# A change to a kernel

A Trainium2 kernel in raw Bass. Each change is traced through the code before it is run; then its result is given, and at the end why.

## The reference

~~~python
import numpy as np
import jax
import jax.numpy as jnp
def _softmax(x, axis=-1):
    return jax.nn.softmax(x, axis=axis)
def _gelu(x):
    return jax.nn.gelu(x, approximate=True)
def _silu(x):
    return jax.nn.silu(x)
def _sigmoid(x):
    return jax.nn.sigmoid(x)
def _layernorm(x, axis=-1, eps=1e-05):
    m = jnp.mean(x, axis=axis, keepdims=True)
    v = jnp.var(x, axis=axis, keepdims=True)
    return (x - m) / jnp.sqrt(v + eps)
def _scatter_add(tgt, idx, src, axis=0):
    return tgt.at[idx].add(src)
def _segment_sum(src, seg, n):
    return jax.ops.segment_sum(src, seg, n)
kernel_name = 'mk_seq_postln_d1_jaxref_r8_a02440'
def setup_inputs(seed: int=0):
    np.random.seed(seed)
    _w = jnp.asarray
    def _L0_attn_setup():
        import jax, jax.numpy as jnp
        import numpy as np
        import math
        D_MODEL = 128
        NUM_HEADS = 16
        D_HEAD = D_MODEL // NUM_HEADS
        N_FREQ = D_HEAD // 2 + 1
        COMPRESSION_RATIO = 0.5
        def _spectral_filter(t, mask):
            tf = jnp.fft.rfft(t, axis=-1)
            tf = tf * mask
            return jnp.fft.irfft(tf, n=t.shape[-1], axis=-1).astype(t.dtype)
        key = jax.random.key(seed)
        k_x, k_qkv, k_out, k_b, k_m = jax.random.split(key, 5)
        B, S = (2, 256)
        x = jax.random.normal(k_x, (B, S, D_MODEL), dtype=jnp.float32)
        w_qkv = jax.random.normal(k_qkv, (D_MODEL, 3 * D_MODEL), dtype=jnp.float32) / math.sqrt(D_MODEL)
        w_out = jax.random.normal(k_out, (D_MODEL, D_MODEL), dtype=jnp.float32) / math.sqrt(D_MODEL)
        b_out = jax.random.normal(k_b, (D_MODEL,), dtype=jnp.float32) * 0.01
        init_logit = math.log(COMPRESSION_RATIO / (1.0 - COMPRESSION_RATIO))
        mask_logits = init_logit + 0.1 * jax.random.normal(k_m, (N_FREQ,), dtype=jnp.float32)
        return {'x': x, 'w_qkv': w_qkv, 'w_out': w_out, 'b_out': b_out, 'mask_logits': mask_logits}
    _L0_attn_in = _L0_attn_setup()
    def _L0_ffn_setup():
        import jax, jax.numpy as jnp
        import numpy as np
        B, S, D, F, E = (2, 256, 128, 512, 8)
        LN_EPS = 1e-05
        def _layer_norm(x, gamma, beta):
            mu = jnp.mean(x, axis=-1, keepdims=True)
            var = jnp.mean(jnp.square(x - mu), axis=-1, keepdims=True)
            return (x - mu) * jax.lax.rsqrt(var + LN_EPS) * gamma + beta
        key = jax.random.key(seed)
        ks = jax.random.split(key, 8)
        def xavier(k, shape):
            fan_in, fan_out = (shape[-1], shape[-2])
            a = jnp.sqrt(6.0 / (fan_in + fan_out))
            return jax.random.uniform(k, shape, jnp.float32, -a, a)
        return {'tgt': jax.random.normal(ks[0], (B, S, D), jnp.float32), 'Wr': xavier(ks[1], (E, D)), 'br': jnp.zeros((E,), jnp.float32), 'W1': xavier(ks[2], (E, F, D)), 'b1': jnp.zeros((E, F), jnp.float32), 'W2': xavier(ks[3], (E, D, F)), 'b2': jnp.zeros((E, D), jnp.float32), 'gamma': jnp.ones((D,), jnp.float32), 'beta': jnp.zeros((D,), jnp.float32)}
    _L0_ffn_in = _L0_ffn_setup()
    _d = {'L0_attn_x': _L0_attn_in['x'], 'L0_attn_w_qkv': _L0_attn_in['w_qkv'], 'L0_attn_w_out': _L0_attn_in['w_out'], 'L0_attn_b_out': _L0_attn_in['b_out'], 'L0_attn_mask_logits': _L0_attn_in['mask_logits'], 'L0_ffn_Wr': _L0_ffn_in['Wr'], 'L0_ffn_br': _L0_ffn_in['br'], 'L0_ffn_W1': _L0_ffn_in['W1'], 'L0_ffn_b1': _L0_ffn_in['b1'], 'L0_ffn_W2': _L0_ffn_in['W2'], 'L0_ffn_b2': _L0_ffn_in['b2'], 'L0_ffn_gamma': _L0_ffn_in['gamma'], 'L0_ffn_beta': _L0_ffn_in['beta']}
    _x0 = _d['L0_attn_x']
    _d['L0_attn_x'] = jax.random.normal(jax.random.fold_in(jax.random.key(seed), 1), (8, 512, 128), dtype=_x0.dtype)
    del _x0
    return _d
def reference(L0_attn_x, L0_attn_w_qkv, L0_attn_w_out, L0_attn_b_out, L0_attn_mask_logits, L0_ffn_Wr, L0_ffn_br, L0_ffn_W1, L0_ffn_b1, L0_ffn_W2, L0_ffn_b2, L0_ffn_gamma, L0_ffn_beta):
    def _L0_attn_ref(x, w_qkv, w_out, b_out, mask_logits):
        import jax, jax.numpy as jnp
        import numpy as np
        import math
        D_MODEL = 128
        NUM_HEADS = 16
        D_HEAD = D_MODEL // NUM_HEADS
        N_FREQ = D_HEAD // 2 + 1
        COMPRESSION_RATIO = 0.5
        def _spectral_filter(t, mask):
            tf = jnp.fft.rfft(t, axis=-1)
            tf = tf * mask
            return jnp.fft.irfft(tf, n=t.shape[-1], axis=-1).astype(t.dtype)
        B, S, D = x.shape
        H, dh = (NUM_HEADS, D_HEAD)
        qkv = x @ w_qkv
        q, k, v = jnp.split(qkv, 3, axis=-1)
        to_heads = lambda t: t.reshape(B, S, H, dh).transpose(0, 2, 1, 3)
        q, k, v = (to_heads(q), to_heads(k), to_heads(v))
        mask = jax.nn.sigmoid(mask_logits)
        q = _spectral_filter(q, mask)
        k = _spectral_filter(k, mask)
        scores = jnp.einsum('bhqd,bhkd->bhqk', q, k) / math.sqrt(dh)
        attn = jax.nn.softmax(scores, axis=-1)
        out = jnp.einsum('bhqk,bhkd->bhqd', attn, v)
        out = out.transpose(0, 2, 1, 3).reshape(B, S, D)
        return out @ w_out + b_out
    def _L0_ffn_ref(tgt, Wr, br, W1, b1, W2, b2, gamma, beta):
        import jax, jax.numpy as jnp
        import numpy as np
        B, S, D, F, E = (2, 256, 128, 512, 8)
        LN_EPS = 1e-05
        def _layer_norm(x, gamma, beta):
            mu = jnp.mean(x, axis=-1, keepdims=True)
            var = jnp.mean(jnp.square(x - mu), axis=-1, keepdims=True)
            return (x - mu) * jax.lax.rsqrt(var + LN_EPS) * gamma + beta
        logits = jnp.einsum('bsd,ed->bse', tgt, Wr) + br
        top_v, top_i = jax.lax.top_k(logits, 2)
        top_w = jax.nn.softmax(top_v, axis=-1)
        n_exp = logits.shape[-1]
        router_w = jnp.sum(jax.nn.one_hot(top_i, n_exp, dtype=top_w.dtype) * top_w[..., None], axis=-2)
        h = jnp.einsum('bsd,efd->bsef', tgt, W1) + b1
        h = jax.nn.relu(h)
        o = jnp.einsum('bsef,edf->bsed', h, W2) + b2
        tgt2 = jnp.einsum('bsed,bse->bsd', o, router_w)
        return _layer_norm(tgt + tgt2, gamma, beta)
    x = L0_attn_x
    x = _layernorm(x + _L0_attn_ref(x, L0_attn_w_qkv, L0_attn_w_out, L0_attn_b_out, L0_attn_mask_logits), axis=-1)
    x = _layernorm(x + _L0_ffn_ref(x, L0_ffn_Wr, L0_ffn_br, L0_ffn_W1, L0_ffn_b1, L0_ffn_W2, L0_ffn_b2, L0_ffn_gamma, L0_ffn_beta), axis=-1)
    return x
_drawn_inputs = setup_inputs
def setup_inputs(seed=0):
    import zlib
    import numpy as np
    out = dict(_drawn_inputs(seed))
    spreads = {'L0_ffn_br': (0.0, 0.1),
     'L0_ffn_b1': (0.0, 0.1),
     'L0_ffn_b2': (0.0, 0.1),
     'L0_ffn_gamma': (1.0, 0.2),
     'L0_ffn_beta': (0.0, 0.1)}
    factors = {'L0_attn_b_out': 3.32, 'L0_attn_mask_logits': 23.25}
    for name, (base, spread) in spreads.items():
        noise = np.random.default_rng([zlib.crc32(name.encode()), seed]).standard_normal(out[name].shape)
        drawn = base * np.exp(spread * noise) if base else spread * noise
        out[name] = jnp.asarray(drawn.astype(out[name].dtype))
    for name, factor in factors.items():
        out[name] = (out[name] * factor).astype(out[name].dtype)
    return out
~~~

## The kernel

This version passes the check below. Parts that the changes do not touch are left out, as marked.

~~~python
from contextlib import ExitStack
import numpy as np
import concourse.bass as bass
from concourse import mybir
from concourse.alu_op_type import AluOpType as ALU
ACT = mybir.ActivationFunctionType
F32 = mybir.dt.float32
F32R = mybir.dt.float32r
BF16 = mybir.dt.bfloat16
I32 = mybir.dt.int32
U32 = mybir.dt.uint32
X = mybir.AxisListType.X
NB = 8
# ... lines 14 to 16 left out
HS = 32
STEPS = HS * NB
LAG = 15
T_XIN, T_Q, T_K, T_FIRST, T_HALF, T_V, T_MX = -40, -36, -34, -25, 4, 13, 11
T_PV = LAG + 3
T_OE = T_PV + 7
# ... lines 23 to 25 left out
T_RANK, T_SEND = 78, 80
# ... lines 27 to 48 stand in the diff
    def wait_ge(self, sem, n):
        if n > self.passed.get(id(sem), 0):
            self.engine.wait_ge(sem, n)
            self.passed[id(sem)] = n
def batch_at(G, offset):
    b, rest = divmod(G - offset, HS)
    return b if rest == 0 and 0 <= b < NB else None
def group_at(G, offset):
# ... lines 57 to 63 stand in the diff
    return u if 0 <= u < STEPS else None
TICKS = range(T_XIN, G_END)
def ring_order():
    uses = []
    for G in TICKS:
# ... lines 69 to 71 left out
        for name, at in (("q", T_Q), ("k", T_K), ("v", T_V)):
# ... lines 73 to 76 left out
        for half in range(2):
# ... lines 78 to 81 left out
        if tile_at(G, T_XT) is not None:
            uses.append(("x", tile_at(G, T_XT)))
        if tile_at(G, T_ZT) is not None:
# ... lines 85 to 91 stand in the diff
                  basis, center, ident_c, tri_c, base_c, table_c, betaT, out):
    with ExitStack() as ctx:
        def sb(name, shape, dt=F32):
            return ctx.enter_context(nc.sbuf_tensor(name, shape, dt))
        def psum(name, shape):
            return ctx.enter_context(nc.psum_tensor(name, shape, F32))
        def sem(name):
            return ctx.enter_context(nc.semaphore(name))
        def sems(name, n):
            return [sem(f"{name}{i}") for i in range(n)]
        def dram(name, shape, dt=F32):
# ... lines 103 to 109 stand in the diff
        d_fill, d_fb, d_send = sem("d_fill"), sems("d_fb", 4), sems("d_send", 2)
        d_w, d_xb, d_yd = sems("d_w", WB), sems("d_xb", XB), sems("d_yd", ZB)
        d_yc, d_fin = sems("d_yc", 12), sems("d_fin", 4)
        s_ones, s_eps, s_idr, s_tri, s_zero, s_sig, s_cm, s_fold, s_set, s_whi, s_wlo = (
            sem(f"s_{n}") for n in ("ones", "eps", "idr", "tri", "zero", "sig", "cm", "fold", "set", "whi", "wlo"))
# ... lines 115 to 119 left out
        s_qhi, s_vs, s_qt, s_mhi, s_mlo, s_rec, s_xtb, s_on, s_r = (
            sem(f"s_{n}") for n in ("qhi", "vs", "qt", "mhi", "mlo", "rec", "xtb", "on", "r"))
        s_bn, s_mv, s_rs, s_x1, s_lg, s_top, s_idx, s_idf, s_one, s_gap, s_gexp, s_den, s_wa = (
            sem(f"s_{n}") for n in ("bn", "mv", "rs", "x1", "lg", "top", "idx", "idf", "one", "gap",
                                    "gexp", "den", "wa"))
        s_oh, s_pos, s_base, s_tab, s_nil = sem("s_oh"), sem("s_pos"), sem("s_base"), sem("s_tab"), sem("s_nil")
# ... lines 126 to 134 stand in the diff
        ident = sb("ident", [128, 128])
        CW = sb("CW", [128, 136])
# ... lines 137 to 141 left out
        ga, be = sb("ga", [128, 128]), sb("be", [128, 128])
        brs = sb("brs", [128, 8])
        ml = sb("ml", [128, 8])
        epsb = sb("epsb", [128, 1])
# ... lines 146 to 158 stand in the diff
        xTs = [sb(f"xTs{i}", [128, 512]) for i in range(4)]
# ... lines 160 to 163 left out
        M = [sb(f"M{i}", [128, 4, 128], F32R) for i in range(2)]
# ... lines 165 to 179 left out
        m01 = [sb(f"m01{i}", [128, 40], BF16) for i in range(2)]
# ... lines 181 to 199 stand in the diff
        yc = [pf[:, 1024 * i:1024 * i + 1024].rearrange("p (c t d) -> p c t d", c=2, t=4) for i in range(3)]
        F = [pf[:, 3072 + 512 * i:3072 + 512 * i + 512].rearrange("p (t d) -> p t d", t=4) for i in range(4)]
        bs = Oe[:].rearrange("p a b -> p (a b)")
        wqk_t, cm = Oc[:, 0:256], Oc[:, 256:384]
# ... lines 204 to 213 stand in the diff
            return ap.unsqueeze(2).to_broadcast([128, 4, 8])
        def over_t(ap, n, t=4):
            return ap.unsqueeze(1).to_broadcast([128, t, n])
        freed_by = {"t": s_exp, "q": s_qc, "k": s_qc, "v": s_vs, "mx": s_qt, "out": s_r, "rank": s_base,
                    "x": s_xl, "z": s_z}
# ... lines 219 to 224 left out
        def bank(name, n):
            return psT[PLACE[name, n] % 3]
        def head_v(b, kt, h):
            return Vp[b % 2][:, 256 * kt + 16 * h:256 * kt + 16 * h + 32]
# ... lines 229 to 235 stand in the diff
            sp.dma_start(wqk_t, wqkvT).then_inc(d_first, 16)
# ... lines 237 to 255 left out
            row, expert = [None] * ALL_TILES, None
            for G in TICKS:
# ... lines 258 to 262 left out
                for w, at in ((0, T_Q + 2), (1, T_K + 2)):
# ... lines 264 to 274 left out
                    hi, lo = qhi[:, w, :], qlo[:, w, :]
                    for r, s in ((0, hi), (1, lo if w else hi), (2, hi if w else lo)):
                        sp.dma_start(qk_dram[i][r, :, w, :], s.bitcast(F32)).then_inc(d_qw[i], 16)
                for half, at in ((0, T_FIRST), (1, T_HALF)):
# ... lines 279 to 287 left out
                    c = slice(2048 * half, 2048 * half + 2048)
                    for j in range(4):
                        sp.dma_start(QK[i][32 * j:32 * j + 24].rearrange("p g w q -> p (g w q)")[:, c].bitcast(F32),
                                     rows_of[j, :, c]).then_inc((d_q0, d_q1)[half][i], 16)
# ... lines 292 to 308 stand in the diff
                    k = GROUP_OF[b]
                    r0 = 512 * (b - GROUPS[k][0])
                    dst = xs[k][0:8 * REGION[k], :].rearrange("(e w) c -> e w c", e=8)[:, r0:r0 + 512, :]
                    sp.dma_start(dst.rearrange("e (p r) c -> p e (r c)", r=4),
                                 fill[:].unsqueeze(1).to_broadcast([128, 8, 512])
# ... lines 314 to 341 left out
                if i is not None:
                    k = 0 if i < TILES[0] else 1
                    n = i - k * TILES[0]
                    if n == 0:
                        o.wait_ge(s_tab, 2 * (k + 1))
                        lo, hi = GROUPS[k]
                        for c in range(2):
                            o.wait_ge(d_send[c], 64 * hi)
                        o.wait_ge(d_fill, 32)
                        for b in range(lo, hi):
# ... lines 352 to 376 stand in the diff
                    sp.dma_start(out_v[b], F[b % 4]).then_inc(d_fin[b % 4], 16)
            for i in range(4):
                o.wait_ge(d_fin[i], 16 * NB // 4)
        def tensor_program():
# ... lines 381 to 392 left out
            for G in TICKS:
# ... lines 394 to 422 left out
                if u is not None:
                    slot, half = divmod(u, 2)
# ... lines 425 to 431 left out
                    for j in range(4):
                        mm = pe.matmul(psO[32 * j:32 * j + 32, c], head_v(b, kt, 4 * g + j),
# ... lines 434 to 445 left out
                if b is not None:
                    o.wait_ge(d_v, 16)
                    ps = take("v", b)
                    for t in range(4):
                        mm = pe.matmul(ps[:, 128 * t:128 * t + 128], xTs[b % 4][:, 128 * t:128 * t + 128], wvs[:],
# ... lines 451 to 453 left out
                if n is not None:
# ... lines 455 to 460 left out
                    for t in range(4):
                        mm = pe.matmul(ps[:, 128 * t:128 * t + 128], M[n % 2][:, t, :], identR[:], start=False,
                                       stop=t == 3)
                    mm.then_inc(p_mx, 1)
                for half in range(2):
                    b = batch_at(G, T_OUT + half)
                    if b is not None:
# ... lines 468 to 470 left out
                        for t in range(2):
                            c = slice(256 * half + 128 * t, 256 * half + 128 * t + 128)
                            pe.matmul(ps[:, 136 * t:136 * t + 136], On[:, c], woX[:], start=True, stop=False)
                            mm = pe.matmul(ps[:, 136 * t:136 * t + 136], xTb[:, c], CW[:], start=False, stop=True)
                        mm.then_inc(p_out, 1)
                b = batch_at(G, T_RANK)
                if b is not None:
# ... lines 478 to 481 left out
                    for s in range(1, 5):
                        mm = pe.matmul(ps[:, 8 * s:40], ones[:], m01[b % 2][:, 0:40 - 8 * s], start=False, stop=s == 4)
                    mm.then_inc(p_rank, 1)
                i = tile_at(G, T_XT)
                if i is not None:
# ... lines 487 to 528 stand in the diff
            o = Once(act)
            o.wait_ge(d_first, 48)
            act.activation(ml[:, 0:5], ml[:, 0:5], ACT.Exp, scale=-1.0).then_inc(s_sig, 1)
            o.wait_ge(s_fold, 2)
            act.mul(wqk[:, 0, :], psS[0][:, 0, 0:128], float(SCALE)).then_inc(s_set, 1)
            act.copy(wqk[:, 1, :], psS[0][:, 0, 128:256]).then_inc(s_set, 1)
            for G in TICKS:
# ... lines 536 to 593 left out
                i = tile_at(G, T_XT)
                if i is not None:
                    o.wait_ge(p_x, i + 1)
                    if i < 2:
# ... lines 598 to 626 stand in the diff
                        o.wait_ge(s_eps, 1)
# ... lines 628 to 636 stand in the diff
            dve.memset(On[:], 0.0).then_inc(s_zero, 1)
# ... lines 638 to 651 left out
            for G in TICKS:
# ... lines 653 to 738 left out
                for k in range(2):
                    if G == HS * (GROUPS[k][1] - 1) + T_TABLE:
                        table(o, k)
# ... lines 742 to 751 stand in the diff
                    o.wait_ge(s_hh, n + 1)
                    dve.tensor_tensor(hL[n % 4], hF[n % 3], hH[n % 4], ALU.subtract).then_inc(s_hl, 1)
                for b in final_at(G, "sum"):
                    f, y = F[b % 4], yc[b % 3]
                    o.wait_ge(s_x1b, b + 1)
# ... lines 757 to 777 left out
                    else:
                        for t in range(4):
                            first(t)
                            second(t, 2 * t + 1)
# ... lines 782 to 813 stand in the diff
                for b in final_at(G, "rs1"):
                    o.wait_ge(s_sd[1], b + 1)
                    if b:
# ... lines 817 to 827 stand in the diff
                o.wait_ge(s_tcount, before + n)
            cnt = tsum[:, 3, 0:8]
            o.wait_ge(s_base, 2 + hi - 1)
            dve.tensor_tensor(cnt, base[:, k, :], base0[:, k, :], ALU.subtract).then_inc(s_tcount, 1)
            done(1)
            dve.tensor_tensor(tcmp[:, 0:8, 0:most], cnt.unsqueeze(2).to_broadcast([128, 8, most]),
                              thr[:, 0:most].unsqueeze(1).to_broadcast([128, 8, most]), ALU.is_gt).then_inc(s_tcount, 1)
# ... lines 835 to 860 stand in the diff
            o = Once(pool)
# ... lines 862 to 872 left out
            for G in TICKS:
                n = group_at(G, T_MX - 2)
                if n is not None:
# ... lines 876 to 879 left out
                        o.wait_ge(p_mx, n - 1)
# ... lines 881 to 886 stand in the diff
                    pool.tensor_copy(tri[:], Dr[:, 0:128]).then_inc(s_tri, 1)
                for w, at in ((0, T_Q + 1), (1, T_K + 1)):
                    b = batch_at(G, at)
# ... lines 890 to 896 left out
                if (G - 3) % 8 == 0 and 0 <= e < 8:
# ... lines 898 to 900 left out
                    raw, hi = rw[:, e % 2, 512 * k:512 * k + 512], W[e % WB][:, 1024 * k:1024 * k + 512]
# ... lines 902 to 951 left out
                for n in range(8):
                    b = batch_at(G, T_SEND + n)
                    if b is not None:
# ... lines 955 to 959 left out
                        pool.indirect_dma_start(
                            xs[k], bass.IndirectOffsetOnAxis(posi[:, b, c, q:q + 1], 0),
                            X1[:, b, q, :], None).then_inc(d_send[b % 2], 16)
                b = batch_at(G, T_BETA)
                if b is not None:
# ... lines 965 to 993 stand in the diff
        scalar_program()
        vector_program()
        gpsimd_program()
def _constants():
# ... lines 998 to 1007 left out
                        basis[8 * h + a, f, 16 * d + 4 * j + g] = c[a, d]
# ... lines 1009 to 1015 stand in the diff
            "tri_c": tri, "base_c": base.reshape(16), "table_c": table}
# ... lines 1017 to 1049 left out
~~~

## The check

Each version is built for the chip and then run in the instruction-level simulator with its race detector on. The run must end, and the outputs must be finite and agree with the reference within bounds. A version can fail by a data race, a semaphore race, a deadlock, NaN or inf, wrong values, a read of memory that it has not written, or a refusal by the build. The simulator fills memory that was never written with NaN and refuses most reads of bytes that still belong to an earlier tile. The race detector takes semaphore waits and drains, with what follows from them, as order. Queue order serves between TensorE's matmuls and transposes, except in the row-tile case below; on another engine it does not order a compute instruction's write after an earlier compute instruction's read, whatever the distance. It also counts as data races, when nothing orders them, two engines on one PSUM bank and 32-partition quadrant, reads included; two matmuls from different row tiles of one tiling mode into one bank and quadrant; and two Pool instructions in which different Q7 cores both read or both write the same 16 partitions, the cores being counted from each operand's start partition. A wait on an engine's compute instruction covers its earlier compute instructions. Most reads of SBUF or PSUM bytes last written under another tensor's name are refused, padding included.

## Change 1, to the kernel above

~~~diff
--- before.py
+++ after.py
@@ -27,22 +27,24 @@
 T_TABLE, T_BETA = T_RANK + 3, T_SEND + 10
 T_FILL, SPARE_AT = 10, (121, 153)
 GROUPS = ((0, 6), (6, 8))
-TILES = [(2 * 512 * (hi - lo) + 8 * 511) // 512 for lo, hi in GROUPS]
-SPARE = [n - 2 * (hi - lo) for n, (lo, hi) in zip(TILES, GROUPS)]
+TR, RP = 256, 2
+TILES = [(2 * 512 * (hi - lo) + 8 * (TR - 1)) // TR for lo, hi in GROUPS]
+SPARE = [n - 2 * 512 * (hi - lo) // TR for n, (lo, hi) in zip(TILES, GROUPS)]
 REGION = [512 * (hi - lo) for lo, hi in GROUPS]
 ALL_TILES = sum(TILES)
-UNITS = 4 * ALL_TILES
+UNITS = 2 * ALL_TILES
 GROUP_OF = [0] * 6 + [1] * 2
 T_B = STEPS + 2
 D_Y = 3
-Y_FREE = -(-(STEPS + T_PV + 1 - T_B - D_Y) // 4)
-T_XT, T_LOAD, T_YE, T_ZT = -3, -8, 4 + D_Y, 5 + D_Y
-C_AT = [T_B + 4 * (TILES[0] - 1) + T_ZT + 4 + 6 * k for k in range(6)]
-C_AT += [max(C_AT[5] + 13, T_B + 4 * (ALL_TILES - 1) + T_ZT + 2) + 3 * k for k in range(2)]
-C_STAGES = ("load", "sum", "sd0", "cent", "res", "sd1", "rs1", "norm1", "store")
-C_APART = [dict(zip(C_STAGES, at)) for at in ((0, 7, 8, 9, 11, 13, 14, 16, 18), (0, 1, 1, 2, 3, 3, 4, 4, 5))]
+Y_FREE = -(-(STEPS + T_PV + 1 - T_B - D_Y) // 2)
+T_XT, T_LOAD, T_YE, T_ZT = -3, -9, 2 + D_Y, 3 + D_Y
+C_AT = [T_B + 2 * (TILES[0] - 1) + T_ZT + 4 + 5 * k for k in range(6)]
+C_AT += [max(C_AT[5] + 17, T_B + 2 * (ALL_TILES - 1) + T_ZT + 2) + 3 * k for k in range(2)]
+C_STAGES = ("load", "sum", "sd0", "rs0", "norm0", "gam", "res", "sd1", "rs1", "norm1", "store")
+C_APART = [dict(zip(C_STAGES, at)) for at in ((0, 8, 9, 10, 11, 14, 16, 17, 18, 19, 21),
+                                              (0, 1, 1, None, None, None, 2, 3, 3, 4, 5))]
 G_END = C_AT[7] + 6
-XB, WB, ZB = 4, 4, 3
+XB, WB, ZB = 4, 5, 3
 class Once:
     def __init__(self, engine):
         self.engine, self.passed = engine, {}
@@ -57,7 +59,7 @@
     n, rest = divmod(G - offset, 8)
     return n if rest == 0 and 0 <= n < 4 * NB else None
 def tile_at(G, offset):
-    i, rest = divmod(G - T_B - offset, 4)
+    i, rest = divmod(G - T_B - offset, 2)
     return i if rest == 0 and 0 <= i < ALL_TILES else None
 def step_at(G, offset):
     u = G - offset
@@ -85,7 +87,7 @@
             uses.append(("z", tile_at(G, T_ZT)))
     return uses
 def final_at(G, stage):
-    return [b for b in range(NB) if G == C_AT[b] + C_APART[b // 6][stage]]
+    return [b for b in range(NB) if C_APART[b // 6][stage] is not None and G == C_AT[b] + C_APART[b // 6][stage]]
 USES = ring_order()
 PLACE = {use: n for n, use in enumerate(USES)}
 def build_program(nc, x, xT, wqkvT, wv, w_outT, b_out, mlog, wrT, br, w1T, w2T, biasT, gamma, beta,
@@ -103,7 +105,7 @@
             return nc.dram_tensor(name, shape, dt, kind="Internal").ap()
         pe, act, dve, pool, sp = nc.tensor, nc.scalar, nc.vector, nc.gpsimd, nc.sync
         d_first, d_v, d_out_w, d_rest, d_id = (sem(f"d_{n}") for n in ("first", "v", "out_w", "rest", "id"))
-        d_raw, d_ws = sems("d_raw", 2), sem("d_ws")
+        d_raw, d_ws, d_bias = sems("d_raw", 2), sem("d_ws"), sem("d_bias")
         d_x = sems("d_x", 4)
         d_qw, d_q0, d_q1, d_ow, d_ol, d_dl, d_rw, d_rl = (
             sems(f"d_{n}", 2) for n in ("qw", "q0", "q1", "ow", "ol", "dl", "rw", "rl"))
@@ -126,9 +128,8 @@
         s_xh, s_xl, s_b2, s_h, s_relu, s_hh, s_y, s_ye, s_z = (
             sem(f"s_{n}") for n in ("xh", "xl", "b2", "h", "relu", "hh", "y", "ye", "z"))
         s_hl = sem("s_hl")
-        s_f, s_x1b, s_c0, s_cent, s_f2, s_nm, s_fin = (
-            sem(f"s_{n}") for n in ("f", "x1b", "c0", "cent", "f2", "nm", "fin"))
-        s_cbn, s_cmv, s_sd, s_crs = (sems(f"s_{n}", 2) for n in ("cbn", "cmv", "sd", "crs"))
+        s_f, s_x1b, s_n0, s_cent, s_f2, s_fin = (sem(f"s_{n}") for n in ("f", "x1b", "n0", "cent", "f2", "fin"))
+        s_cbn, s_cmv, s_sd, s_crs, s_nm = (sems(f"s_{n}", 2) for n in ("cbn", "cmv", "sd", "crs", "nm"))
         psS = [psum(f"psS{i}", [128, 2, 512]) for i in range(2)]
         psT = [psum(f"psT{i}", [128, 512]) for i in range(3)]
         psO = psum("psO", [128, 512])
@@ -146,13 +147,14 @@
         tri, ones = sb("tri", [128, 128], BF16), sb("ones", [128, 128], BF16)
         bT = sb("bT", [128, 1])
         base0, base = sb("base0", [128, 2, 8]), sb("base", [128, 2, 8])
-        TC = sb("TC", [128, 8 + 64 + 19 + 8])
+        TC = sb("TC", [128, 12 + 64 + 31 + 8])
         fill = sb("fill", [128, 512])
         QK = [sb(f"QK{i}", [128, 4, 2, 512], F32R) for i in range(2)]
         P = sb("P", [128, 12, 512])
         X1 = sb("X1", [128, 8, 4, 128])
-        W = [sb(f"W{i}", [128, 2048], F32R) for i in range(WB)]
-        BT = [sb(f"BT{i}", [128, 5]) for i in range(WB)]
+        bias = sb("bias", [128, 8, 5])
+        W = [sb(f"W{i}", [128, 2056], F32R) for i in range(WB)]
+        BT = [w[:, 2048:2053].bitcast(F32) for w in W]
         rw = sb("rw", [128, 2, 1024])
         Vp = [sb(f"V{i}", [128, 1040]) for i in range(2)]
         V = [v[:, 0:1024].rearrange("p (t h d) -> p t h d", t=4, h=16) for v in Vp]
@@ -181,19 +183,19 @@
         pos, sel = sb("pos", [128, 4, 8]), sb("sel", [128, 2, 4, 8])
         posf = sb("posf", [128, 8])
         nt_e, end_e = sb("nt_e", [128, 8]), sb("end_e", [128, 8])
-        tcmp, tsum = sb("tcmp", [128, 19, 8]), sb("tsum", [128, 4, 19])
-        tab = [sb(f"tab{i}", [128, 2, 19], I32) for i in range(2)]
-        XT = [sb(f"XT{i}", [128, 4, 128]) for i in range(XB)]
+        tcmp, tsum = sb("tcmp", [128, 31, 12]), sb("tsum", [128, 4, 31])
+        tab = [sb(f"tab{i}", [128, 2, 31], I32) for i in range(2)]
+        XT = [sb(f"XT{i}", [128, RP, 128]) for i in range(XB)]
         hL = [sb(f"hL{i}", [128, 512], F32R)[:] for i in range(4)]
-        yT = [sb(f"yT{i}", [128, 512])[:] for i in range(2)]
-        zt = [sb(f"zt{i}", [128, 4, 128]) for i in range(ZB)]
+        yT = [sb(f"yT{i}", [128, TR])[:] for i in range(2)]
+        zt = [sb(f"zt{i}", [128, RP, 128]) for i in range(ZB)]
         cst = [sb(f"cst{i}", [128, 4, 6]) for i in range(2)]
         cmv = [sb(f"cmv{i}", [128, 4, 2]) for i in range(2)]
         csd, crs = ([sb(f"{n}{i}", [128, 4]) for i in range(2)] for n in ("csd", "crs"))
-        cnm = sb("cnm", [128, 4])
+        cnm = [sb(f"cnm{i}", [128, 4]) for i in range(2)]
         qk0 = QK[0][:].rearrange("p g w q -> p (g w q)")
-        xh = [qk0[:, 512 * i:512 * i + 512] for i in range(2)]
-        xl = [qk0[:, 1024 + 512 * i:1024 + 512 * i + 512] for i in range(2)]
+        xh = [qk0[:, 512 * i:512 * i + TR] for i in range(2)]
+        xl = [qk0[:, 1024 + 512 * i:1024 + 512 * i + TR] for i in range(2)]
         hH = [qk0[:, 2048 + 512 * i:2048 + 512 * i + 512] for i in range(4)]
         hF = [rw[:].rearrange("p a b -> p (a b)")[:, 512 * i:512 * i + 512] for i in range(3)]
         pf = P[:].rearrange("p a b -> p (a b)")
@@ -204,10 +206,10 @@
         qk_dram = [dram(f"qk_dram{i}", (3, 128, 2, 512)) for i in range(2)]
         o_dram = [dram(f"o_dram{i}", (16, 32, 512)) for i in range(2)]
         r_dram = [dram(f"r_dram{i}", (16, 512)) for i in range(2)]
-        ws = dram("ws", (8, 128, 2048))
-        xs = [dram(f"xs{i}", (8 * REGION[i] + 512 * SPARE[i], 128)) for i in range(2)]
+        ws = dram("ws", (8, 128, 2056))
+        xs = [dram(f"xs{i}", (8 * REGION[i] + TR * SPARE[i], 128)) for i in range(2)]
         out_v = out.rearrange("b (t p) d -> b p t d", p=128)
-        thr, lower, iota, iota8 = TC[:, 0:8], TC[:, 8:72], TC[:, 72:91], TC[:, 91:99]
+        thr, lower, iota, iota8 = TC[:, 0:12], TC[:, 12:76], TC[:, 76:107], TC[:, 107:115]
         def rows(ap_row, n=128):
             return ap_row.partition_broadcast(n)
         def over(ap):
@@ -229,7 +231,7 @@
         def h_bank(n):
             return (psS[0][:, 0, :], psS[0][:, 1, :], psS[1][:, 0, :])[n % 3]
         def y_bank(i):
-            return psO[:] if i >= Y_FREE and (i - Y_FREE) % 2 == 0 else psS[1][:, 1, :]
+            return psO[:, 0:TR] if i >= Y_FREE and (i - Y_FREE) % 2 == 0 else psS[1][:, 1, 0:TR]
         def sync_program():
             o = Once(sp)
             sp.dma_start(bs[:, 0:640], basis).then_inc(d_first, 16)
@@ -292,17 +294,23 @@
                 e = (G - 14) // 16
                 if (G - 14) % 16 == 0 and 0 <= e < 8:
                     o.wait_ge(s_wlo, 2 * e + 2)
-                    sp.dma_start(ws[e], W[e % WB][:].bitcast(F32)).then_inc(d_ws, 16)
+                    sp.dma_start(ws[e][:, 0:2048], W[e % WB][:, 0:2048].bitcast(F32)).then_inc(d_ws, 16)
                     if e < 6:
                         sp.dma_start(rw[:, e % 2, 0:512], w1T[:, 512 * e + 1024:512 * e + 1536]
                                      ).then_inc(d_raw[e % 2], 16)
                         sp.dma_start(rw[:, e % 2, 512:1024], w2T[:, 512 * e + 1024:512 * e + 1536]
                                      ).then_inc(d_raw[e % 2], 16)
+                if G == 24:
+                    sp.dma_start(bias[:], biasT.rearrange("e p c -> p e c")).then_inc(d_bias, 16)
+                if G == 58:
+                    o.wait_ge(s_b2, 1)
+                    sp.dma_start(ws[:, :, 2048:2053].rearrange("e p c -> p e c"), bias[:]).then_inc(d_bias, 16)
                 if G in SPARE_AT:
                     i = SPARE_AT.index(G)
                     o.wait_ge(s_nil, 1)
-                    sp.dma_start(xs[i][8 * REGION[i]:, :].rearrange("(s p r) c -> p s (r c)", p=128, r=4),
-                                 fill[:].unsqueeze(1).to_broadcast([128, SPARE[i], 512])).then_inc(d_fill, 16)
+                    sp.dma_start(xs[i][8 * REGION[i]:, :].rearrange("(s p r) c -> p s (r c)", p=128, r=RP),
+                                 fill[:, 0:128 * RP].unsqueeze(1).to_broadcast([128, SPARE[i], 128 * RP])
+                                 ).then_inc(d_fill, 16)
                 b = batch_at(G, T_FILL)
                 if b is not None:
                     o.wait_ge(s_nil, 1)
@@ -352,25 +360,24 @@
                             o.wait_ge(d_fb[b % 4], 16 * (b // 4 + 1))
                     if i == 0:
                         o.wait_ge(d_ws, 128)
+                        o.wait_ge(d_bias, 32)
                     expert = sp.value_load(tab[k][0:1, 0, n:n + 1], min_val=0, max_val=7)
-                    row[i] = sp.value_load(tab[k][0:1, 1, n:n + 1], min_val=0, max_val=8 * REGION[k] + 512 * SPARE[k] - 512)
+                    row[i] = sp.value_load(tab[k][0:1, 1, n:n + 1], min_val=0, max_val=8 * REGION[k] + TR * SPARE[k] - TR)
                     if i >= XB:
                         o.wait_ge(p_x, i - XB + 1)
                     sp.dma_start(XT[i % XB][:].rearrange("p r c -> p (r c)"),
-                                 xs[k][bass.ds(row[i], 512), :].rearrange("(p r) c -> p (r c)", r=4)
+                                 xs[k][bass.ds(row[i], TR), :].rearrange("(p r) c -> p (r c)", r=RP)
                                  ).then_inc(d_xb[i % XB], 16)
                     if i >= WB:
-                        o.wait_ge(s_y, 4 * (i - WB) + 4)
+                        o.wait_ge(s_y, 2 * (i - WB) + 2)
                         o.wait_ge(s_ye, i - WB + 1)
                     sp.dma_start(W[i % WB][:].bitcast(F32),
                                  ws[bass.ds(expert, 1)].rearrange("o p c -> p (o c)")).then_inc(d_w[i % WB], 16)
-                    sp.dma_start(BT[i % WB][:], biasT[bass.ds(expert, 1)].rearrange("o p c -> p (o c)")
-                                 ).then_inc(d_w[i % WB], 16)
                 i = tile_at(G, T_ZT + 1)
                 if i is not None:
                     k = 0 if i < TILES[0] else 1
                     o.wait_ge(s_z, i + 1)
-                    sp.dma_start(xs[k][bass.ds(row[i], 512), :].rearrange("(p r) c -> p (r c)", r=4),
+                    sp.dma_start(xs[k][bass.ds(row[i], TR), :].rearrange("(p r) c -> p (r c)", r=RP),
                                  zt[i % ZB][:].rearrange("p r c -> p (r c)")).then_inc(d_yd[i % ZB], 16)
                 for b in final_at(G, "store"):
                     o.wait_ge(s_fin, 4 * (b + 1))
@@ -487,42 +494,49 @@
                     o.wait_ge(d_xb[i % XB], 16 * (i // XB + 1))
                     o.wait_ge(d_id, 16)
                     ps = take("x", i)
-                    for r in range(4):
+                    for r in range(RP):
                         mm = pe.transpose(ps[:, 128 * r:128 * r + 128], XT[i % XB][:, r, 0:128], ident[:])
                     mm.then_inc(p_x, 1)
                 n = G - T_B
                 if 0 <= n < UNITS:
-                    i, c = divmod(n, 4)
+                    i, half = divmod(n, 2)
                     o.wait_ge(s_xl, i + 1)
-                    o.wait_ge(d_w[i % WB], 32 * (i // WB + 1))
+                    o.wait_ge(d_w[i % WB], 16 * (i // WB + 1))
                     o.wait_ge(s_max, STEPS)
                     if n >= 3:
-                        o.wait_ge(s_relu, n - 2)
-                    wh, wl = W[i % WB][:, 128 * c:128 * c + 128], W[i % WB][:, 512 + 128 * c:512 + 128 * c + 128]
-                    pe.matmul(h_bank(n), wh, xl[i % 2], start=True, stop=False)
-                    pe.matmul(h_bank(n), wl, xh[i % 2], start=False, stop=False)
-                    pe.matmul(h_bank(n), wh, xh[i % 2], start=False, stop=True).then_inc(s_h, 1)
+                        o.wait_ge(s_relu, 2 * (n - 2))
+                    for m in range(2):
+                        c = 2 * half + m
+                        bank_c = h_bank(n)[:, TR * m:TR * m + TR]
+                        wh, wl = W[i % WB][:, 128 * c:128 * c + 128], W[i % WB][:, 512 + 128 * c:512 + 128 * c + 128]
+                        pe.matmul(bank_c, wh, xl[i % 2], start=True, stop=False)
+                        pe.matmul(bank_c, wl, xh[i % 2], start=False, stop=False)
+                        pe.matmul(bank_c, wh, xh[i % 2], start=False, stop=True).then_inc(s_h, 1)
                 n = G - T_B - D_Y
                 if 0 <= n < UNITS:
-                    i, c = divmod(n, 4)
+                    i, half = divmod(n, 2)
                     o.wait_ge(s_hl, n + 1)
-                    if c == 0:
+                    if half == 0:
                         if i == Y_FREE:
                             o.wait_ge(s_oe, 4 * NB)
                         if i < Y_FREE:
                             o.wait_ge(s_ye, i)
                         else:
                             o.wait_ge(s_ye, i - 1)
-                    wh = W[i % WB][:, 1024 + 128 * c:1024 + 128 * c + 128]
-                    wl = W[i % WB][:, 1536 + 128 * c:1536 + 128 * c + 128]
-                    pe.matmul(y_bank(i), wh, hL[n % 4], start=c == 0, stop=False)
-                    pe.matmul(y_bank(i), wl, hH[n % 4], start=False, stop=False)
-                    pe.matmul(y_bank(i), wh, hH[n % 4], start=False, stop=c == 3).then_inc(s_y, 1)
+                    for m in range(2):
+                        c = 2 * half + m
+                        rest, high = hL[n % 4][:, TR * m:TR * m + TR], hH[n % 4][:, TR * m:TR * m + TR]
+                        wh = W[i % WB][:, 1024 + 128 * c:1024 + 128 * c + 128]
+                        wl = W[i % WB][:, 1536 + 128 * c:1536 + 128 * c + 128]
+                        pe.matmul(y_bank(i), wh, rest, start=c == 0, stop=False)
+                        pe.matmul(y_bank(i), wl, high, start=False, stop=False)
+                        mm = pe.matmul(y_bank(i), wh, high, start=False, stop=c == 3)
+                    mm.then_inc(s_y, 1)
                 i = tile_at(G, T_ZT)
                 if i is not None:
                     o.wait_ge(s_ye, i + 1)
                     ps = take("z", i)
-                    for r in range(4):
+                    for r in range(RP):
                         mm = pe.transpose(ps[:, 128 * r:128 * r + 128], yT[i % 2][:, 128 * r:128 * r + 128], ident[:])
                     mm.then_inc(p_z, 1)
         def scalar_program():
@@ -598,29 +612,37 @@
                         o.wait_ge(s_t, 2 * (STEPS - HS))
                     else:
                         o.wait_ge(s_h, 4 * (i - 1))
-                    act.copy(xh[i % 2], bank("x", i)[:]).then_inc(s_xh, 1)
+                    act.copy(xh[i % 2], bank("x", i)[:, 0:TR]).then_inc(s_xh, 1)
                 i = tile_at(G, T_YE)
                 if i is not None:
-                    o.wait_ge(s_y, 4 * i + 4)
+                    o.wait_ge(s_y, 2 * i + 2)
                     if i >= 2:
                         o.wait_ge(p_z, i - 1)
-                    o.wait_ge(s_b2, i + 1)
                     act.activation(yT[i % 2], y_bank(i), ACT.Identity, bias=BT[i % WB][:, 4:5]).then_inc(s_ye, 1)
                 n = G - T_B
                 if 0 <= n < UNITS:
-                    i, c = divmod(n, 4)
-                    o.wait_ge(s_h, n + 1)
+                    i, half = divmod(n, 2)
                     if n < 3:
                         o.wait_ge(s_wlo, 16)
                     else:
                         o.wait_ge(s_hl, n - 2)
-                    act.activation(hF[n % 3], h_bank(n), ACT.Relu, bias=BT[i % WB][:, c:c + 1]).then_inc(s_relu, 1)
+                    for m in range(2):
+                        c = 2 * half + m
+                        o.wait_ge(s_h, 2 * n + m + 1)
+                        act.activation(hF[n % 3][:, TR * m:TR * m + TR], h_bank(n)[:, TR * m:TR * m + TR], ACT.Relu,
+                                       bias=BT[i % WB][:, c:c + 1]).then_inc(s_relu, 1)
                 i = tile_at(G, T_ZT)
                 if i is not None:
                     o.wait_ge(p_z, i + 1)
                     if i >= ZB:
                         o.wait_ge(d_yd[i % ZB], 16 * (i // ZB))
-                    act.copy(zt[i % ZB][:].rearrange("p r c -> p (r c)"), bank("z", i)[:]).then_inc(s_z, 1)
+                    act.copy(zt[i % ZB][:].rearrange("p r c -> p (r c)"), bank("z", i)[:, 0:TR]).then_inc(s_z, 1)
+                for b in final_at(G, "norm0"):
+                    f = F[b % 4]
+                    o.wait_ge(s_nm[0], b + 1)
+                    for t in range(4):
+                        act.activation(f[:, t, :], f[:, t, :], ACT.Identity, bias=cnm[0][:, t:t + 1],
+                                       scale=crs[0][:, t:t + 1]).then_inc(s_n0, 1)
                 for k in range(2):
                     for b in final_at(G, ("sd0", "sd1")[k]):
                         o.wait_ge(s_cmv[k], 4 * b + 4)
@@ -628,9 +650,9 @@
                         act.activation(csd[k][:], cmv[k][:, :, 1], ACT.Sqrt, bias=epsb[:]).then_inc(s_sd[k], 1)
                 for b in final_at(G, "norm1"):
                     f = F[b % 4]
-                    o.wait_ge(s_nm, b + 1)
+                    o.wait_ge(s_nm[1], b + 1)
                     for t in range(4):
-                        act.activation(f[:, t, :], f[:, t, :], ACT.Identity, bias=cnm[:, t:t + 1],
+                        act.activation(f[:, t, :], f[:, t, :], ACT.Identity, bias=cnm[1][:, t:t + 1],
                                        scale=crs[1][:, t:t + 1]).then_inc(s_fin, 1)
         def vector_program():
             o = Once(dve)
@@ -742,10 +764,10 @@
                 i = tile_at(G, T_XT)
                 if i is not None:
                     o.wait_ge(s_xh, i + 1)
-                    dve.tensor_tensor(xl[i % 2], bank("x", i)[:], xh[i % 2], ALU.subtract).then_inc(s_xl, 1)
+                    dve.tensor_tensor(xl[i % 2], bank("x", i)[:, 0:TR], xh[i % 2], ALU.subtract).then_inc(s_xl, 1)
                 n = G - T_B
                 if 0 <= n < UNITS:
-                    o.wait_ge(s_relu, n + 1)
+                    o.wait_ge(s_relu, 2 * n + 2)
                     if n >= 4:
                         o.wait_ge(s_y, n - 3)
                     dve.tensor_copy(hH[n % 4], hF[n % 3]).then_inc(s_hh, 1)
@@ -782,32 +804,47 @@
                             stats(t, 2 * t + 2)
                     o.wait_ge(s_cbn[0], 4 * b + 4)
                     if b:
+                        o.wait_ge(s_sd[0], b)
+                        o.wait_ge(s_nm[0], min(b, 6))
+                    if b == 7:
                         o.wait_ge(s_cent, 4 * b)
-                        o.wait_ge(s_sd[0], b)
                     for t in range(4):
                         dve.bn_aggr(cmv[0][:, t, :], cst[0][:, t, :]).then_inc(s_cmv[0], 1)
+                for b in final_at(G, "rs0"):
+                    o.wait_ge(s_sd[0], b + 1)
+                    if b:
+                        o.wait_ge(s_n0, 4 * b)
+                    dve.reciprocal(crs[0][:], csd[0][:]).then_inc(s_crs[0], 1)
+                    o.wait_ge(s_crs[0], b + 1)
+                    dve.scalar_tensor_tensor(out=cnm[0][:], in0=cmv[0][:, :, 0], scalar=-1.0, in1=crs[0][:],
+                                             op0=ALU.mult, op1=ALU.mult).then_inc(s_nm[0], 1)
                 for b in final_at(G, "res"):
                     f = F[b % 4]
-                    o.wait_ge(s_sd[0], b + 1)
-                    if b:
-                        o.wait_ge(s_f2, 4 * b)
-                    dve.reciprocal(crs[0][:], csd[0][:]).then_inc(s_crs[0], 1)
-                    if b >= 6:
+                    if b < 6:
+                        o.wait_ge(s_cent, 4 * b + 4)
+                        dve.tensor_tensor(f, f, X1[:, b], ALU.add).then_inc(s_f2, 4)
+                    else:
+                        o.wait_ge(s_sd[0], b + 1)
+                        if b == 6:
+                            o.wait_ge(s_n0, 24)
+                        else:
+                            o.wait_ge(s_f2, 4 * b)
+                        dve.reciprocal(crs[0][:], csd[0][:]).then_inc(s_crs[0], 1)
                         o.wait_ge(s_cmv[0], 4 * b + 4)
                         for t in range(4):
                             dve.scalar_tensor_tensor(out=f[:, t, :], in0=f[:, t, :], scalar=cmv[0][:, t, 0:1], in1=ga[:],
                                                      op0=ALU.subtract, op1=ALU.mult).then_inc(s_cent, 1)
-                    o.wait_ge(s_crs[0], b + 1)
-                    for t in range(4):
-                        o.wait_ge(s_cent, 4 * b + t + 1)
-                        dve.scalar_tensor_tensor(out=f[:, t, :], in0=f[:, t, :], scalar=crs[0][:, t:t + 1],
-                                                 in1=X1[:, b, t, :], op0=ALU.mult, op1=ALU.add).then_inc(s_f2, 1)
+                        o.wait_ge(s_crs[0], b + 1)
+                        for t in range(4):
+                            o.wait_ge(s_cent, 4 * b + t + 1)
+                            dve.scalar_tensor_tensor(out=f[:, t, :], in0=f[:, t, :], scalar=crs[0][:, t:t + 1],
+                                                     in1=X1[:, b, t, :], op0=ALU.mult, op1=ALU.add).then_inc(s_f2, 1)
                     for t in range(4):
                         o.wait_ge(s_f2, 4 * b + t + 1)
                         dve.bn_stats(cst[1][:, t, :], f[:, t, :]).then_inc(s_cbn[1], 1)
                     o.wait_ge(s_cbn[1], 4 * b + 4)
                     if b:
-                        o.wait_ge(s_nm, b)
+                        o.wait_ge(s_nm[1], b)
                         o.wait_ge(s_sd[1], b)
                     for t in range(4):
                         dve.bn_aggr(cmv[1][:, t, :], cst[1][:, t, :]).then_inc(s_cmv[1], 1)
@@ -817,11 +854,11 @@
                         o.wait_ge(s_fin, 4 * b)
                     dve.reciprocal(crs[1][:], csd[1][:]).then_inc(s_crs[1], 1)
                     o.wait_ge(s_crs[1], b + 1)
-                    dve.scalar_tensor_tensor(out=cnm[:], in0=cmv[1][:, :, 0], scalar=-1.0, in1=crs[1][:],
-                                             op0=ALU.mult, op1=ALU.mult).then_inc(s_nm, 1)
+                    dve.scalar_tensor_tensor(out=cnm[1][:], in0=cmv[1][:, :, 0], scalar=-1.0, in1=crs[1][:],
+                                             op0=ALU.mult, op1=ALU.mult).then_inc(s_nm[1], 1)
         def table(o, k):
             nt_k, region = TILES[k], REGION[k]
-            most = region // 512
+            most = region // TR
             lo, hi = GROUPS[k]
             before = (0, 11)[k]
             def done(n):
@@ -835,26 +872,26 @@
             done(2)
             dve.tensor_reduce(nt_e[:], tcmp[:, 0:8, 0:most], X, ALU.add).then_inc(s_tcount, 1)
             done(3)
-            dve.tensor_tensor(tcmp[:, 0:8, :], lower.rearrange("p (a b) -> p a b", a=8), over_t(nt_e[:], 8, 8),
+            dve.tensor_tensor(tcmp[:, 0:8, 0:8], lower.rearrange("p (a b) -> p a b", a=8), over_t(nt_e[:], 8, 8),
                               ALU.mult).then_inc(s_tcount, 1)
             done(4)
-            dve.tensor_reduce(end_e[:], tcmp[:, 0:8, :], X, ALU.add).then_inc(s_tcount, 1)
+            dve.tensor_reduce(end_e[:], tcmp[:, 0:8, 0:8], X, ALU.add).then_inc(s_tcount, 1)
             done(5)
-            dve.tensor_tensor(tcmp[:, 0:nt_k, :], iota[:, 0:nt_k].unsqueeze(2).to_broadcast([128, nt_k, 8]),
+            dve.tensor_tensor(tcmp[:, 0:nt_k, 0:8], iota[:, 0:nt_k].unsqueeze(2).to_broadcast([128, nt_k, 8]),
                               over_t(end_e[:], 8, nt_k), ALU.is_ge).then_inc(s_tcount, 1)
             done(6)
-            dve.tensor_reduce(tsum[:, 0, 0:nt_k], tcmp[:, 0:nt_k, :], X, ALU.add).then_inc(s_tcount, 1)
+            dve.tensor_reduce(tsum[:, 0, 0:nt_k], tcmp[:, 0:nt_k, 0:8], X, ALU.add).then_inc(s_tcount, 1)
             done(7)
-            dve.tensor_tensor(tcmp[:, 0:nt_k, :], tcmp[:, 0:nt_k, :], over_t(nt_e[:], 8, nt_k), ALU.mult
+            dve.tensor_tensor(tcmp[:, 0:nt_k, 0:8], tcmp[:, 0:nt_k, 0:8], over_t(nt_e[:], 8, nt_k), ALU.mult
                               ).then_inc(s_tcount, 1)
             done(8)
-            dve.tensor_reduce(tsum[:, 1, 0:nt_k], tcmp[:, 0:nt_k, :], X, ALU.add).then_inc(s_tcount, 1)
+            dve.tensor_reduce(tsum[:, 1, 0:nt_k], tcmp[:, 0:nt_k, 0:8], X, ALU.add).then_inc(s_tcount, 1)
             done(9)
             dve.tensor_scalar(tab[k][:, 0, 0:nt_k], tsum[:, 0, 0:nt_k], 7.0, None, ALU.min).then_inc(s_tab, 1)
             dve.tensor_tensor(tsum[:, 1, 0:nt_k], iota[:, 0:nt_k], tsum[:, 1, 0:nt_k], ALU.subtract).then_inc(s_tcount, 1)
             dve.tensor_scalar(tsum[:, 0, 0:nt_k], tsum[:, 0, 0:nt_k], float(region), None, ALU.mult).then_inc(s_tcount, 1)
             done(11)
-            dve.scalar_tensor_tensor(out=tab[k][:, 1, 0:nt_k], in0=tsum[:, 1, 0:nt_k], scalar=512.0,
+            dve.scalar_tensor_tensor(out=tab[k][:, 1, 0:nt_k], in0=tsum[:, 1, 0:nt_k], scalar=float(TR),
                                      in1=tsum[:, 0, 0:nt_k], op0=ALU.mult, op1=ALU.add).then_inc(s_tab, 1)
         s_tcount = sem("s_tcount")
         def gpsimd_program():
@@ -881,6 +918,10 @@
                     pool.tensor_copy(m[:, :, :, 24], neg).then_inc(s_mhi, 1)
                     o.wait_ge(s_mhi, n + 1)
                     pool.tensor_tensor(m[:, :, :, 25], neg, m[:, :, :, 24], ALU.subtract).then_inc(s_mlo, 1)
+                if G == 40:
+                    o.wait_ge(d_bias, 16)
+                    pool.tensor_tensor(bias[:, :, 4], bias[:, :, 4], bT[:].to_broadcast([128, 8]), ALU.subtract
+                                       ).then_inc(s_b2, 1)
                 if G == T_Q:
                     o.wait_ge(d_rest, 112)
                     pool.tensor_copy(base[:], base0[:]).then_inc(s_base, 1)
@@ -965,29 +1006,24 @@
                     o.wait_ge(d_rest, 112)
                     o.wait_ge(d_send[b % 2], 128 * (b // 2 + 1))
                     pool.tensor_tensor(X1[:, b], X1[:, b], over_t(be[:], 128), ALU.add).then_inc(s_x1b, 1)
-                i = tile_at(G, T_XT)
-                if i is not None:
-                    o.wait_ge(d_w[i % WB], 32 * (i // WB + 1))
-                    pool.tensor_tensor(BT[i % WB][:, 4:5], BT[i % WB][:, 4:5], bT[:], ALU.subtract).then_inc(s_b2, 1)
-                for b in final_at(G, "cent"):
-                    if b < 6:
-                        f = F[b % 4]
-                        o.wait_ge(s_cmv[0], 4 * b + 4)
-                        pool.tensor_tensor(f, f, cmv[0][:, :, 0:1].to_broadcast([128, 4, 128]), ALU.subtract
-                                           ).then_inc(s_c0, 1)
-                        o.wait_ge(s_c0, b + 1)
-                        pool.tensor_tensor(f, f, over_t(ga[:], 128), ALU.mult).then_inc(s_cent, 4)
-                for b in final_at(G, "load"):
-                    g = GROUP_OF[b]
-                    last = TILES[0] if b < 6 else ALL_TILES
-                    for k in range(ZB):
-                        o.wait_ge(d_yd[k], 16 * len([i for i in range(last) if i % ZB == k]))
-                    if b >= 3:
-                        o.wait_ge(s_f, 8 * (b - 2))
-                    for t in range(4):
+                for b in final_at(G, "gam"):
+                    o.wait_ge(s_n0, 4 * b + 4)
+                    pool.tensor_tensor(F[b % 4], F[b % 4], over_t(ga[:], 128), ALU.mult).then_inc(s_cent, 4)
+                for b in range(NB):
+                    t0 = G - C_AT[b]
+                    some = range(t0, t0 + 1) if b < 6 else range(0, 4 if t0 == 0 else 0)
+                    for t in some:
+                        if not 0 <= t < 4:
+                            continue
+                        if t == 0:
+                            last = TILES[0] if b < 6 else ALL_TILES
+                            for k in range(ZB):
+                                o.wait_ge(d_yd[k], 16 * len([i for i in range(last) if i % ZB == k]))
+                            if b >= 3:
+                                o.wait_ge(s_f, 8 * (b - 2))
                         for c in range(2):
                             pool.indirect_dma_start(
-                                yc[b % 3][:, c, t, :], None, xs[g],
+                                yc[b % 3][:, c, t, :], None, xs[GROUP_OF[b]],
                                 bass.IndirectOffsetOnAxis(posi[:, b, c, t:t + 1], 0)).then_inc(d_yc[4 * (b % 3) + t], 16)
         sync_program()
         tensor_program()
@@ -1009,7 +1045,7 @@
     p = np.arange(128)
     base = np.array([[REGION[g] * e for e in range(8)] for g in range(2)], np.float32)
     lower = (n[None, :] <= n[:, None]).astype(np.float32)
-    table = np.concatenate([512.0 * n, lower.reshape(-1), np.arange(19.0), 1.0 * n]).astype(np.float32)
+    table = np.concatenate([1.0 * TR * np.arange(12), lower.reshape(-1), np.arange(31.0), 1.0 * n]).astype(np.float32)
     center = (np.eye(128) - 1.0 / 128).astype(np.float32)
     tri = (p[:, None] < p[None, :]).astype(np.float32)
     return {"basis": basis.reshape(128, 640), "center": center, "ident_c": np.eye(128, dtype=np.float32),
~~~

### Trace

1. Hunks in order.
- Constants: `TR=256`, `RP=2`; TILES, SPARE, UNITS, tick offsets, C_AT, stages; WB goes from 4 to 5.
- `tile_at`: period 2. `final_at`: allows None.
- Semaphores: `d_bias` and `s_n0` added, `s_nm` now a pair; `s_c0` gone.
- SBUF: `TC`, `bias`, `W` 2056 wide with `BT` as a view, `tcmp`, `tsum`, `tab`, `XT`, `yT`, `zt`, `cnm`, `xh`/`xl`.
- DRAM: `ws` row 2056, `xs` spare rows.
- `y_bank`: 256 columns.
- SP: `ws` and bias stores, spare fill, tile loads and stores.
- PE: two chunks per unit, each `h_bank(n)` split into two column halves.
- ACT: `xh`, `yT`, two ReLUs per unit, `zt`, `norm0`.
- DVE: `xl`, `hH` wait, `rs0`, `res`, `table`.
- Pool: bias subtraction at G=40, `gam`, gathers.
- `_constants`: `thr` with 12 entries, `iota` with 31.

2. Tile counts. Group 0: (6144+2040)//256 = 31. Group 1: (2048+2040)//256 = 15. ALL_TILES = 46, SPARE = 7 and 7. `tab` and `iota` hold 31, `thr` holds 12 = 3072/256. The spare area is 1792 rows = 7·128·2, which fits `(s p r)` with r=2. The ceilings sum to at least 24, so at most 7 spare tiles occur, within `max_val`. The table closes: `tcmp[:, 0:8, 0:most]` uses 12 of 12 columns, later slices 8.

3. Space. `W` grows from 32768 to 41120 bytes; `XT`, `yT` and `zt` shrink by 4096, 2048 and 3072; old `BT` drops 80. `bias` adds 160, `tcmp` 880, `tsum` 192, `tab` 192, `TC` 64, `cnm` 16. Net growth is about 560 bytes. The total cannot be formed, but the growth is small.

4. Bias path. The load gives `d_bias` 16; Pool waits 16, subtracts, raises `s_b2`; SP waits `s_b2` 1 and stores, giving 32; tile 0 waits `d_bias` 32 and `d_ws` 128. All 5 bias columns are in `ws` before a tile load. The write of `bT` is in left-out lines.

5. Are all 2056 columns of a `ws` row written? `ws[e][:, 0:2048]` and `ws[:, :, 2048:2053]` cover 2053. The load `W[i % WB][:].bitcast(F32)` from `ws[bass.ds(expert, 1)]` moves 2056, so three columns of unwritten DRAM travel into `W`. No compute operand reaches them: `BT` ends at 2053 and the matmuls at 2048. Whether a plain DMA copy of such padding is itself refused is not shown. The suspicion stays open.

6. `W` reuse. Tile i ≥ 5 waits `s_y` ≥ 2(i-5)+2 and `s_ye` ≥ i-4. Tile 5 thus waits until tile 0's second y unit and bias read are done; its ReLUs precede those through `s_hl`. Closed. The preparation-phase wait for `W[e % 5]` is left out.

7. `xh`/`xl` reuse. `xh` waits `s_h` ≥ 4(i-1); each tile still raises `s_h` four times, so tile 2 waits for 4, all of tile 0. `xl` follows `s_xh`. Closed. At ACT tick T_B+2i-3 this wants unit 2(i-2)+1, issued by PE in the same tick and needing only a ReLU three units back: no cycle.

8. The h units, n=0 by hand. PE, m=0: three matmuls into `h_bank(0)[:, 0:256]`, that is `psS[0][:, 0, 0:256]`, the last raising `s_h` to 1. PE goes straight on, m=1: three matmuls into `psS[0][:, 0, 256:512]`, raising `s_h` to 2. The second `start=True` clears only bits, per the Trainium skill's PSUM page, so the first half's finished data survive.

9. Who reads that bank meanwhile? ACT runs, for each m, `o.wait_ge(s_h, 2 * n + m + 1)` and then the ReLU over `h_bank(n)[:, TR * m:TR * m + TR]`. For n=0, m=0 the wait is `s_h` ≥ 1, met when the first half is done. The ReLU reads columns 0:256 on all 128 partitions while the m=1 matmuls write columns 256:512 of the same 2 KiB bank (512 fp32).

10. Does anything else order them? ACT's other waits for the unit are `s_wlo` 16 for n<3, else `s_hl` n-2, which concerns unit n-3. PE's wait `s_relu` ≥ 2(n-2) stands before m=0 and also concerns unit n-3; none stands between the halves. For a middle unit, n=10, ACT goes at `s_h` 21 while 22 is pending; for the last, n=91, at 183 while 184 is pending. The Trainium skill's PSUM page says a TensorE write and a ScalarE read of one bank and quadrant collide even at disjoint columns. The check counts it as a data race. This does not close.

11. Rest of the pipeline. `hH` waits `s_relu` 2n+2, both halves; `hF` reuse waits `s_hl` n-2; `hH`/`hL` reuse waits `s_y` n-3, with `s_y` raised once per unit. `y_bank` is released through `s_ye` and accumulates one group with `start=c == 0`. These close.

12. Final stages. `rs0` waits `s_sd[0]` b+1 and `s_n0` 4b before rewriting `crs[0]` and `cnm[0]`; `norm0` waits `s_nm[0]` b+1; `gam` waits `s_n0` 4b+4; `res` waits `s_cent` 4b+4. For b=6 the DVE reciprocal waits `s_n0` 24; for b=7 `bn_aggr` waits `s_cent` 28. `csd[0]` is rewritten only after `s_cmv[0]` of the next batch, which follows the earlier reciprocal on DVE. The arithmetic, (f-mean)·rstd·gamma plus X1, is unchanged. Closed.

13. Weighing. The bank conflict of step 9 starts in the first FFN tile and recurs in later units such as n=10 and n=91, has no ordering wait there, and is named outright by the check. The padding copy of step 5 comes earlier in the program but reaches no operand, so its refusal is less sure. The forecast is a data race: ACT's first-half ReLU against PE's second-half matmuls in one PSUM bank.

Verdict before the run: it fails with a data race (chance of passing: 5 in 100).

### Result

The version produced NaN or inf.

~~~text
NonfiniteError: ws has 384 nan elements, 0.14591439688715954%
~~~

## Trying a fix

Step 5 found it: 384 is 128 partitions times columns 2053 to 2055 of one `ws` row, and 0.1459% of 128·2056. The `W` load must stop at 2053. Step 9's ReLU conflict, not yet reported, is mended too: `s_h` must count both halves.

~~~diff
--- before.py
+++ after.py
@@ -372,6 +372,7 @@
                         o.wait_ge(s_y, 2 * (i - WB) + 2)
                         o.wait_ge(s_ye, i - WB + 1)
-                    sp.dma_start(W[i % WB][:].bitcast(F32),
-                                 ws[bass.ds(expert, 1)].rearrange("o p c -> p (o c)")).then_inc(d_w[i % WB], 16)
+                    sp.dma_start(W[i % WB][:, 0:2053].bitcast(F32),
+                                 ws[bass.ds(expert, 1)].rearrange("o p c -> p (o c)")[:, 0:2053]
+                                 ).then_inc(d_w[i % WB], 16)
                 i = tile_at(G, T_ZT + 1)
                 if i is not None:
@@ -629,5 +630,5 @@
                     for m in range(2):
                         c = 2 * half + m
-                        o.wait_ge(s_h, 2 * n + m + 1)
+                        o.wait_ge(s_h, 2 * n + 2)
                         act.activation(hF[n % 3][:, TR * m:TR * m + TR], h_bank(n)[:, TR * m:TR * m + TR], ACT.Relu,
                                        bias=BT[i % WB][:, c:c + 1]).then_inc(s_relu, 1)
~~~

The load now moves only the 2048 weight and 5 bias columns that were stored, still one DMA worth 16 on `d_w`. Each ReLU starts after both halves of its bank are finished; the tensor engine's next reuse waits on an earlier unit, so no cycle arises. No space is added. The remaining risk is a later fault, in the final stages or in left-out waits, that the early stop hid. Chance of passing: 72 in 100.

The patched version passed the check.

The run confirms that with both edits the version passes; it was not run on a chip. No run tested either edit alone, so it does not show that the ReLU wait was needed; the code and the check's bank rule support it. That wait gives up the overlap of a bank's first ReLU with the second half's matmuls. The patch cures the fault and keeps the change; the three unused columns of `ws` and `W` remain.

## Why change 1 failed

The rule is the check's: never-written memory holds NaN, and the message shows that a DMA source containing it is refused, even when the values are only copied.

Before the change, `ws` rows and `W` were 2048 wide and fully stored, and biases came straight from `biasT`.

On a chip this alone does no harm: matmul slices end at column 2048 and `BT` at 2053, so the stray values reach no operand.

The trace in hindsight. Step 5 found the exact columns but left the point open: "Whether a plain DMA copy of such padding is itself refused is not shown." The check's text points to it: unwritten memory is NaN, and a version fails by NaN or by a read of memory that it has not written. Whether a compute operand reaches the columns does not matter.

Step 13 then ranked the padding as "less sure", and its forecast of a data race was wrong for this run. The load comes first, as the step itself says: the h matmuls wait on `d_w`, which that very load raises.

Steps 8 to 10 describe a separate fault that the printed code supports: `s_h` rises after the first half, and ACT reads a bank that PE is still writing. The failing run stopped before it, so no run reported it. In the patched version both ReLUs of a unit wait for `s_h` at `2 * n + 2`, which counts both halves. The Trainium skill's PSUM page says such a collision does harm on a chip.

To carry over. When a change widens a buffer, compare the columns stored with the columns that a later instruction reads; under this check, never-written padding that is merely copied already fails, even if no compute operand uses it.
